# A change to a kernel

A Trainium2 kernel in raw Bass. Each change is traced through the code before it is run; then its result is given, and at the end why.

## The inputs

From the reference program:

~~~python
kernel_name = 'mk_flamingo_gated_d4_seqx_r8_5b54b5'
~~~

The reference program's inputs, by name, type and shape:

~~~text
x: float32 [32, 128, 128]
ctx_2048: float32 [32, 128, 256]
itok_Bx1_68_817: int32 [32, 1]
mask_BxS2_ik0: int32 [32, 128]
mask_BxS2_if0: int32 [32, 128]
g_xattn: float32 [4]
g_ffn: float32 [4]
L0_xattn_b: float32 [128]
L0_ffn_w1_w: float32 [512, 128]
L0_ffn_w1_s: float32 [512]
L0_ffn_w2_w: float32 [512, 128]
L0_ffn_w2_s: float32 [512]
L0_ffn_h1_w: float32 [512, 512]
L0_ffn_h1_s: float32 [512]
L0_ffn_h2_w: float32 [512, 512]
L0_ffn_h2_s: float32 [512]
L0_ffn_w3_w: float32 [128, 512]
L0_ffn_w3_s: float32 [128]
L1_xattn_w_qkv: float32 [384, 128]
L1_xattn_w_proj: float32 [128, 128]
L1_xattn_b_proj: float32 [128]
L1_ffn_g1: float32 [128]
L1_ffn_g2: float32 [128]
L1_ffn_w_down: float32 [128, 64]
L1_ffn_wq: float32 [64, 64]
L1_ffn_wk: float32 [64, 64]
L1_ffn_wv: float32 [64, 64]
L1_ffn_w_up: float32 [64, 128]
L1_ffn_router_w: float32 [128, 8]
L1_ffn_w1: float32 [8, 128, 256]
L1_ffn_w2: float32 [8, 256, 128]
L1_ffn_w3: float32 [8, 128, 256]
L2_xattn_b: float32 [1]
L2_ffn_gamma: float32 [128]
L2_ffn_beta: float32 [128]
L2_ffn_Wg: float32 [8, 128]
L2_ffn_bg: float32 [8]
L2_ffn_W1: float32 [8, 512, 128]
L2_ffn_b1: float32 [8, 512]
L2_ffn_W2: float32 [8, 128, 512]
L2_ffn_b2: float32 [8, 128]
L3_xattn_W_in: float32 [128, 128]
L3_xattn_b_in: float32 [128]
L3_xattn_g_res: float32 [128]
L3_xattn_g_init: float32 [256]
L3_ffn_w_gate: float32 [512, 128]
L3_ffn_w_up: float32 [512, 128]
L3_ffn_w_down: float32 [128, 512]
~~~

## The kernel

This version passes the check below. Parts that the changes do not touch are left out, as marked.

~~~python
from contextlib import ExitStack
import numpy as np
import concourse.bass as bass
from concourse import mybir
F32 = mybir.dt.float32
BF16 = mybir.dt.bfloat16
I32 = mybir.dt.int32
ALU = mybir.AluOpType
ACT = mybir.ActivationFunctionType
AX = mybir.AxisListType
B, S, D = 32, 128, 128
NP = B // 2
NG = B // 4
PVLAG = 2
EPS = 1e-5
COLS = (("L0_xattn_b", 1), ("L2_b", 1), ("w1_s", 4), ("w2_s", 4), ("h1_s", 4), ("h2_s", 4), ("w3_s", 1), ("g1", 1), ("g2", 1),
        ("gamma", 1), ("beta", 1), ("g_res", 1), ("b1", 32))
SMALL = (("w_qkvT", 128, 384), ("w_projT", 128, 128), ("w_down", 128, 64), ("wqk", 64, 128), ("wqk_sw", 64, 128), ("wv", 64, 64),
         ("w_up", 64, 128), ("router_w", 128, 8), ("WgT", 128, 8), ("W_inT", 128, 128))
CST = {}
def by_place(n, d):
    return np.arange(n * d).reshape(n, d).T.reshape(-1)
def const_block():
# ... lines 24 to 27 left out
    def put(name, a):
        CST[name] = (sum(p.shape[1] for p in parts), a.shape[1])
        parts.append(np.ascontiguousarray(a, f))
    put("ident", (j == t).astype(f))
    put("tri", (j <= t).astype(f))
# ... lines 33 to 54 left out
class Queues:
    def __init__(self, nc, ctx):
        self.nc = nc
        self.names = ["pe", "dve", "act", "pool", "sp"]
        self.list = {n: [] for n in self.names}
        self.count = {n: 0 for n in self.names}
        self.sem = {n: ctx.enter_context(nc.semaphore("done_" + n)) for n in self.names}
        self.dsem = {}
        self.dcount = {}
        self.ctx = ctx
    def put(self, eng, fn, waits, inc=True):
        self.list[eng].append((fn, tuple(w for w in waits if w is not None), (self.sem[eng], 1) if inc else None))
        if inc:
            self.count[eng] += 1
        return (self.sem[eng], self.count[eng])
    def dma(self, name, out, in_, waits=(), eng="sp", **kw):
        if name not in self.dsem:
            self.dsem[name] = self.ctx.enter_context(self.nc.semaphore("dma_" + name))
            self.dcount[name] = 0
        self.dcount[name] += 16
        self.list[eng].append((lambda e: e.dma_start(out, in_, **kw), tuple(w for w in waits if w is not None),
                               (self.dsem[name], 16)))
        return (self.dsem[name], self.dcount[name])
    def emit(self, eng, handle):
        seen = {}
        for fn, waits, inc in self.list[eng]:
            for s, v in waits:
                if seen.get(s.name, 0) < v:
                    handle.wait_ge(s, v)
                    seen[s.name] = v
            ins = fn(handle)
            if ins is not None and inc is not None:
                ins.then_inc(*inc)
def build(nc, io, out, cu, stop=99):
    ctx = ExitStack()
    with ctx:
        Q = Queues(nc, ctx)
        def sb(name, shape, dt=F32):
            return ctx.enter_context(nc.sbuf_tensor(name, shape, dt))
        def dve(fn, *w, inc=True):
            return Q.put("dve", fn, w, inc)
        def act(fn, *w):
            return Q.put("act", fn, w)
        def pool(fn, *w):
            return Q.put("pool", fn, (*w, (Q.sem["pool"], Q.count["pool"])))
        def pe(fn, *w, inc=False):
            return Q.put("pe", fn, w, inc)
        PSB = [ctx.enter_context(nc.psum_tensor(f"psb{i}", [128, 512], F32)) for i in (0, 1)]
        PSD = [ctx.enter_context(nc.psum_tensor(f"psd{i}", [128, 1024], F32)) for i in (0, 1)]
        PSB += [PSD[0][:, 0:512], PSD[0][:, 512:1024], PSD[1][:, 0:512], PSD[1][:, 512:1024]]
        PSB += [ctx.enter_context(nc.psum_tensor(f"psb{i}", [128, 512], F32)) for i in (6, 7)]
        PSB = [b[:, :] for b in PSB]
# ... lines 107 to 109 left out
        def C(name):
            o, w = CST[name]
            return cst[:, o:o + w]
        X = sb("X", [128, B, D])
        U = sb("U", [128, B, D])
        WB = sb("WB", [128, 6144])
        WS = sb("WS", [128, 1216])
        Q8 = sb("Q8", [128, 3, 4096], BF16)
        K8 = sb("K8", [128, 3, 4096], BF16)
        KS = sb("KS", [128, 3, 4096], BF16)
        HB = sb("HB", [128, 8, 512])
        AT = sb("AT", [128, 2, 512])
        TT = K8[:, :, :].rearrange("p a b -> p (a b)").bitcast(F32)
# ... lines 123 to 145 left out
        VA = sb("VA", [128, 4, 2 * 144])
        VS = sb("VS", [128, 4, 2 * 144])
        mneg = sb("mneg", [128, 4, 16])
        mres = sb("mres", [128, 16])
        mcb = sb("mcb", [128, 4, 48], BF16)
        mT = sb("mT", [48, 4, 128], BF16)
# ... lines 152 to 154 left out
        LG = sb("LG", [128, B, 8])
        GT = sb("GT", [128, B, 8])
        OE = sb("OE", [128, 2, 512])
        def scratch(name, n=128):
            return nc.dram_tensor(name, [NP, 6, n, 256], BF16, kind="Internal").ap()
# ... lines 160 to 166 left out
        def k_load(p):
            k_raw[p] = Q.dma(f"kin{p % 2}", sp32[:, p % 2, :], io["kT"][:, 256 * p:256 * p + 256], (sp_free[p % 2],))
        cut = (0, 4, 16, 32)
        t_x = []
        def x_load(i):
            t = Q.dma(f"x{i}", X[:, cut[i]:cut[i + 1], :], io["x"][cut[i]:cut[i + 1]].rearrange("b t d -> t b d"))
            t_x.extend([t] * (cut[i + 1] - cut[i]))
# ... lines 174 to 185 left out
        for name, n in COLS:
            col_at[name] = sum(w for nm, w in COLS[:len(col_at)])
        t_cols = Q.dma("cols", cols[:, 0:sum(w for _, w in COLS)], io["cols"])
        def col(name, i=0):
            return cols[:, col_at[name] + i:col_at[name] + i + 1]
        def row_bc(name, k, n=128):
            return io[name].rearrange("(a n) -> a n", a=1)[:, 0:n].broadcast_to([128, n])
# ... lines 193 to 205 left out
        def load_weights():
            nonlocal t_ws
            for name in wb:
                t_wb.append(Q.dma("wb", wb[name], io[name]))
            for name, _, _ in SMALL:
                t_ws = Q.dma("ws", wsm[name], io[name])
            del t_wb[:-1]
# ... lines 213 to 219 left out
        def clear(put, tile, ones):
            t = []
            for p in range(3):
                t1 = put(lambda e, p=p: e.memset(tile[0:96, p, :], 0.0))
                if ones:
                    t1 = put(lambda e, p=p: e.memset(tile[96:128, p, :], 1.0))
                t.append(t1)
            return t
        t_z = [clear(dve, Q8, False), clear(dve, K8, True)]
        t_ones = pool(lambda e: e.memset(VA[:, :, :], 1.0))
        t_ones = pool(lambda e: e.memset(VS[:, :, :], 1.0))
        t_z.append([None] * 3)
        t = dve(lambda e: e.tensor_copy(btmp[:, :], ints[:, 0, :]), t_i)
        t = dve(lambda e: e.tensor_scalar(btmp[:, :], btmp[:, :], C("iota_p"), -1.0, ALU.is_gt, ALU.add), t, t_cst)
# ... lines 234 to 238 left out
        for i in range(2):
            b3 = biasc[:, i, :].rearrange("p (c b) -> p c b", c=3)
            t = dve(lambda e, i=i, b3=b3: e.tensor_copy(b3[:, 0, :], bias[:, i, :]), t)
            t = dve(lambda e, i=i, b3=b3: e.tensor_tensor(btmp[:, :], bias[:, i, :], b3[:, 0, :], ALU.subtract), t)
            t = dve(lambda e, i=i, b3=b3: e.tensor_copy(b3[:, 1, :], btmp[:, :]), t)
            t = dve(lambda e, i=i, b3=b3: e.tensor_tensor(b3[:, 2, :], btmp[:, :], b3[:, 1, :], ALU.subtract), t)
            tp = pe(lambda e, i=i: e.transpose(PSB[7].bitcast(BF16)[0:96, 128 * i:128 * i + 128], biasc[:, i, :], identb[:, :]),
                    t, t_idb, bank_free[7], inc=True)
# ... lines 247 to 249 left out
        st_free = [None] * 4
        turn = [0]
        def norm_in(src, n, waits, eps=EPS, rms=False):
            k = turn[0] % 4
            turn[0] += 1
            for j in range(n):
                t = dve(lambda e, j=j: e.bn_stats(st[:, k, j, :], src[:, j, :]), *waits, st_free[k])
# ... lines 257 to 260 left out
            if rms:
                t = pool(lambda e: e.tensor_tensor(r0, m, m, ALU.mult), t)
                t = pool(lambda e: e.tensor_tensor(r0, r0, v, ALU.add), t)
                t = pool(lambda e: e.tensor_scalar(r0, r0, eps, None, ALU.add), t)
            else:
                t = pool(lambda e: e.tensor_scalar(r0, v, eps, None, ALU.add), t)
            t = pool(lambda e: e.tensor_tensor(r1, r0, C("half")[:, 0:n].unsqueeze(2), ALU.pow), t, t_cst)
            return src, n, k, t, rms
        def norm_out(state, outs, waits=(), width=128, view=lambda a: a):
            src, n, k, t, rms = state
            for j in range(n):
                if rms:
                    t2 = dve(lambda e, j=j: e.tensor_scalar(outs(j), view(src[:, j, 0:width]), rs[:, k, j, 1:2], None, ALU.mult), t, *waits)
                else:
                    t2 = dve(lambda e, j=j: e.tensor_scalar(outs(j), view(src[:, j, :]), mv[:, k, j, 0:1], rs[:, k, j, 1:2],
                                                            ALU.subtract, ALU.mult), t, *waits)
            st_free[k] = t2
            return t2
        def norm(src, n, waits, outs, rms=False):
            return norm_out(norm_in(src, n, waits, rms=rms), outs)
        xn_free = [None, None]
        xT_free = [None, None]
        def turned(k, n, bank, t, scale=None, bcol=None, dst=None, dst_free=None):
            dst = xT[:, k, 0:128 * n] if dst is None else dst
            for j in range(n):
                tp = pe(lambda e, j=j: e.transpose(PSB[bank][:, 128 * j:128 * j + 128], xn[:, k, 128 * j:128 * j + 128],
                                                   C("ident")), t, bank_free[bank], t_cst, inc=(j == n - 1))
            xn_free[k] = tp
            s = 1.0 if scale is None else scale
            bz = 0.0 if bcol is None else bcol
            f = ACT.Identity if bcol is not None else ACT.Copy
            ta = act(lambda e: e.activation(dst, PSB[bank][:, 0:128 * n], f, bias=bz, scale=s), tp, xT_free[k], dst_free, t_cols)
            bank_free[bank] = ta
            return ta
        r32_free = [None, None]
        def split(src, dst, t, free, which):
            eng = (pool, dve)[which]
            r = r32[:, which, :]
            t = eng(lambda e: e.tensor_copy(dst[:, 0, :], src), t, free)
            t = eng(lambda e: e.tensor_tensor(r, src, dst[:, 0, :], ALU.subtract), t, r32_free[which])
            t_src = t
            t = eng(lambda e: e.tensor_copy(dst[:, 1, :], r), t)
            t = eng(lambda e: e.tensor_tensor(dst[:, 2, :], r, dst[:, 1, :], ALU.subtract), t)
            r32_free[which] = t
            return t_src, t
        comp_free = [None] * 4
        comp_turn = [0]
        def split_out(src, t, dests, p, which=0):
# ... lines 309 to 313 left out
            for kind, lo, n, sc in dests:
                for c, (at_, m) in enumerate(((0, 3), (3, 2), (5, 1))):
                    if kind == "q":
                        a = dst[lo:lo + n, 0:m, :]
                    else:
                        a = dst[lo:lo + n, c:c + 1, :].broadcast_to([n, m, 256])
                    td = Q.dma(f"comp{k}", sc[p, at_:at_ + m].rearrange("c p t -> p c t"), a, (t,))
            comp_free[k] = td
            return t_src, td
        def load_rows(tile, name, sc, at_, dh, H, p, waits):
            dst = place(tile, at_, H)
            if dh == 16:
                for par in range(2):
                    src = sc[p].rearrange("c (d h e) t -> (c d) h e t", d=8, e=2)[:, :, par, :]
                    t = Q.dma(f"{name}{at_}", dst[48 * par:48 * par + 48, :].rearrange("r (h t) -> r h t", h=8), src, waits)
                return t
            return Q.dma(f"{name}{at_}", dst[0:6 * dh, :], sc[p].rearrange("c (d h) t -> (c d) (h t)", d=dh), waits)
        def place(tile, at_, H):
            w = 256 * H
            return tile[:, at_ * w // 4096, at_ * w % 4096:at_ * w % 4096 + w]
        def k_split(p):
            sp_free[p % 2], k_in[p] = split_out(sp32[:, p % 2, :], k_raw[p], (("k", 0, 128, sc_k),), p, 1)
            if p + 2 < NP:
                k_load(p + 2)
        x_tok = dict(enumerate(t_x))
        u_tok = {}
        q8_free = t_z[0]
        k8_free = t_z[1]
        ks_free = t_z[2]
        va_free = [t_ones] * 4
        vs_free = [t_ones] * 4
        vr_free = [None] * 3
        pt_free = [None] * 8
        mn_free = [None] * 4
        mcb_free = [None] * 4
        mres_free = [None]
        mT_free = [None] * 4
        rec_free = [None] * 2
        oe_free = [None] * 2
        side = []
        slot_no = [0]
        misc_turn = [0]
        def soon(fn, delay=2):
            side.append((slot_no[0] + delay, fn))
        def run_side(n):
            for _ in range(n):
                for i, (at_, fn) in enumerate(side):
                    if at_ <= slot_no[0]:
                        side.pop(i)
                        fn()
                        break
        def misc():
            misc_turn[0] += 1
            return 6 + misc_turn[0] % 2
        def attention(H, dh, vd, ctx_kb, self_kb, prep, finish, bias_i=None, causal=False):
            R = 48 // H
            LAG = 2 if H == 16 else 4
            nkb = len(ctx_kb) + len(self_kb)
            tiles = [K8] * len(ctx_kb) + [KS] * len(self_kb)
            vts = [VA] * len(ctx_kb) + [VS] * len(self_kb)
            RQ = 96
            per_s = 4 // nkb
            n_s = H // per_s
            n_st = (H // 4) * nkb
            prepped = {}
            ready_m = {}
            chain = {}
            pv_wait = []
            nst = [0]
            for bk in (4, 5):
                bank_free[bk] = dve(lambda e, bk=bk: e.memset(PSB[bk], 0.0), bank_free[bk])
            def vh(vt, p, b2):
                return vt[:, p % 4, 0:2 * H * (vd + 1)].rearrange("p (b h d) -> p b h d", b=2, h=H)[:, b2]
            def head(tile, p, b2, h, rows_):
                return place(tile, p % R, H)[0:rows_, 256 * h + 128 * b2:256 * h + 128 * b2 + 128]
            def s_unit(b, i):
                p, b2 = divmod(b, 2)
                bank = i % 2
                w = [bank_free[bank], *prepped[p]["qk"]]
                extra = bias_i is not None or causal
                for hh in range(per_s):
                    h = i * per_s + hh
                    for kb in range(nkb):
                        o = PSB[bank][:, 128 * (hh * nkb + kb):128 * (hh * nkb + kb) + 128]
                        last = hh == per_s - 1 and kb == nkb - 1
                        t = pe(lambda e, o=o, h=h, kb=kb, st_=(hh == 0 and kb == 0), sp_=not extra: e.matmul(
                            o, head(Q8, p, b2, h, RQ), head(tiles[kb], p, b2, h, RQ), start=st_, stop=sp_,
                            skip_group_check=True), *w, inc=last and not extra)
                        w = []
                if bias_i is not None:
                    t = pe(lambda e: e.matmul(PSB[bank].rearrange("p (h k) -> p h k", h=4), selbb[:, b:b + 1].broadcast_to([96, 128]),
                                              biasT[:, bias_i, :].unsqueeze(1).broadcast_to([96, 4, 128]), start=False, stop=True,
                                              skip_group_check=True), t_biasT, t_cb, inc=True)
                if causal:
                    t = pe(lambda e: e.matmul(PSB[bank].rearrange("p (h k) -> p h k", h=4), identb[:, :],
                                              cnegb[:, 0, :].unsqueeze(1).broadcast_to([128, 4, 128]), start=False, stop=True,
                                              skip_group_check=True), t_cb, inc=True)
                tr = dve(lambda e: e.tensor_reduce(mneg[:, b % 4, i * per_s:(i + 1) * per_s],
                                                   PSB[bank].rearrange("p (h k) -> p h k", h=per_s), AX.X, ALU.max, negate=True),
                         t, mn_free[b % 4])
                bank_free[bank] = tr
                if i == n_s - 1:
                    k = b % 4
                    c3 = mcb[:, k, 0:3 * H].rearrange("p (c h) -> p c h", c=3)
                    mn = mneg[:, b % 4, 0:H]
                    t1 = pool(lambda e: e.tensor_copy(c3[:, 0, :], mn), tr, mcb_free[k])
                    t1 = pool(lambda e: e.tensor_tensor(mres[:, 0:H], mn, c3[:, 0, :], ALU.subtract), t1, mres_free[0])
                    mn_free[b % 4] = t1
                    t1 = pool(lambda e: e.tensor_copy(c3[:, 1, :], mres[:, 0:H]), t1)
                    t1 = pool(lambda e: e.tensor_tensor(c3[:, 2, :], mres[:, 0:H], c3[:, 1, :], ALU.subtract), t1)
                    mres_free[0] = t1
                    chain[b] = t1
                    side.insert(0, (slot_no[0] + 3, lambda: m_turn(b)))
            def m_turn(b):
                p, b2 = divmod(b, 2)
                k = b % 4
                mb = misc()
                o = PSB[mb].bitcast(BF16)[0:3 * H, 0:128]
                t = pe(lambda e: e.transpose(o, mcb[:, k, 0:3 * H], identb[:, :]), chain[b], t_idb, bank_free[mb], inc=True)
                mcb_free[k] = t
                t = act(lambda e: e.activation(mT[0:3 * H, k, :], o, ACT.Copy), t, mT_free[k])
                bank_free[mb] = t
                dst = place(Q8, p % R, H)[96:99, :].rearrange("c (h t) -> c h t", h=H)[:, :, 128 * b2:128 * b2 + 128]
                for c in range(3):
                    t2 = Q.dma(f"m{k}", dst[c:c + 1], mT[c * H:c * H + H, k, :], (t, *prepped[p]["qk"]), eng="act")
                mT_free[k] = t2
                ready_m[b] = t2
            def st_unit(b, i):
                p, b2 = divmod(b, 2)
                G, kb = divmod(i, nkb)
                n = nst[0]
                nst[0] += 1
                bk = 2 + n % 2
                w = [bank_free[bk], ready_m[b]]
                for hh in range(4):
                    h = 4 * G + hh
                    o = PSB[bk][:, 128 * hh:128 * hh + 128]
                    t = pe(lambda e, o=o, h=h, hh=hh: e.matmul(o, head(tiles[kb], p, b2, h, 99), head(Q8, p, b2, h, 99),
                                                              start=(hh == 0), stop=not causal, skip_group_check=True),
                           *w, inc=(hh == 3 and not causal))
                    w = []
                if causal:
                    t = pe(lambda e: e.matmul(PSB[bk].rearrange("p (h k) -> p h k", h=4), identb[:, :],
                                              cnegb[:, 1, :].unsqueeze(1).broadcast_to([128, 4, 128]), start=False, stop=True,
                                              skip_group_check=True), t_cb, inc=True)
                bz = 0.0 if bias_i is None else bias[:, bias_i, b:b + 1]
                slot = n % 8
                te = act(lambda e: e.activation(HB[:, slot, :], PSB[bk], ACT.Exp, bias=bz), t, pt_free[slot], t_bias)
                bank_free[bk] = te
                if b2 == 1 and i == n_st - 1:
                    q8_free[p % R] = t
                    if ctx_kb:
                        k8_free[p % R] = t
                    if self_kb:
                        ks_free[p % R] = t
                return (b, G, kb, slot, te)
            got = {}
            def pv_unit(u):
                b, G, kb, slot, te = u
                got.setdefault((b, G), []).append((kb, slot, te))
                if kb != nkb - 1:
                    return
                p, b2 = divmod(b, 2)
                k = b % 2
                bk = 4 + k
                blocks = got.pop((b, G))
                w = [x[2] for x in blocks] + [*prepped[p]["v"]]
                if G == 0:
                    w.append(bank_free[bk])
                for kb_, slot_, _ in blocks:
                    for hh in range(4):
                        h = 4 * G + hh
                        o = PSB[bk][32 * hh:32 * hh + vd + 1, 128 * G:128 * G + 128]
                        t = pe(lambda e, o=o, h=h, hh=hh, kb_=kb_, slot_=slot_: e.matmul(
                            o, vh(vts[kb_], p, b2)[:, h, :], HB[:, slot_, 128 * hh:128 * hh + 128],
                            start=(kb_ == 0), stop=(kb_ == nkb - 1), skip_group_check=True), *w, inc=(hh == 3))
                        w = []
                    pt_free[slot_] = t
                if G == H // 4 - 1:
                    if b2 == 1:
                        pv_done.add(p)
                        if ctx_kb:
                            va_free[p % 4] = t
                        if self_kb:
                            vs_free[p % 4] = t
                    te = act(lambda e: e.activation(OE[:, k, 0:32 * H], PSB[bk][:, 0:32 * H], ACT.Copy), t, oe_free[k])
                    bank_free[bk] = te
                    soon(lambda: pv_turn(b, te), 2)
            def pv_turn(b, te):
                k = b % 2
                mb = misc()
                for G in range(H // 4):
                    t = pe(lambda e, G=G: e.transpose(PSB[mb][:, 128 * G:128 * G + 128], OE[:, k, 128 * G:128 * G + 128], C("ident")),
                           te, bank_free[mb], inc=(G == H // 4 - 1))
                oe_free[k] = t
                o3 = PSB[mb][:, 0:32 * H].rearrange("p (h d) -> p h d", h=H)
                t = dve(lambda e: e.reciprocal(rec[:, k, 0:H], o3[:, :, vd]), t, rec_free[k])
                t = dve(lambda e: e.tensor_tensor(otmp[:, k, 0:H * vd].rearrange("p (h d) -> p h d", h=H), o3[:, :, 0:vd],
                                                  rec[:, k, 0:H].unsqueeze(2).broadcast_to([128, H, vd]), ALU.mult), t)
                bank_free[mb] = t
                finish(b, k, t)
            coming = {}
            pv_done = set()
            at_ = lambda p: p % R
            def stage(p):
                if len(coming.get(p, ())) > 1:
                    if coming[p][0].__name__ == "vv" and p >= 4 and p - 4 not in pv_done:
                        soon(lambda: stage(p), 1)
                    else:
                        coming[p].pop(0)()
            def copy(p):
                if p >= 4 and p - 4 not in pv_done:
                    soon(lambda: copy(p), 1)
                else:
                    prepped[p]["v"].append(prepped[p].pop("copy")())
            def loaded(p):
                for f in coming[p][:-1]:
                    f()
                prepped[p] = coming.pop(p)[-1]()
                if "copy" in prepped[p]:
                    soon(lambda: copy(p), 4)
            load_step = {p: max(2 * (p - R) + 1 + LAG, 2 * p - 4) for p in range(NP)}
            ahead = [p for p in range(NP) if load_step[p] < 0]
            both = [prep(p, at_) for p in ahead]
            n = len(both[0]) - 1
            for i in range(n + 2 * len(both) - 2):
                for j, fs in enumerate(both):
                    if 0 <= i - 2 * j < n:
                        fs[i - 2 * j]()
            for p, fs in zip(ahead, both):
                coming[p] = fs[-1:]
                loaded(p)
            for tstep in range(B + LAG):
                tasks = []
                if tstep < B:
                    tasks.append([lambda i=i: s_unit(tstep, i) for i in range(n_s)])
                if tstep >= LAG:
                    tasks.append([lambda i=i: ("st", st_unit(tstep - LAG, i)) for i in range(n_st)])
                order = sorted(((i + 0.5) / len(g), gi, f) for gi, g in enumerate(tasks) for i, f in enumerate(g))
                for pp in range(NP):
                    if pp not in ahead and max(0, load_step[pp] - (2 if H == 16 else 4)) == tstep:
                        coming[pp] = prep(pp, at_)
                        gap = max(2, (n_s + n_st) // 5)
                        for i in range(len(coming[pp]) - 1):
                            soon(lambda pp=pp: stage(pp), 1 + i * gap)
                for _, _, f in order:
                    r = f()
                    if r is not None:
                        pv_wait.append(r[1])
                        if len(pv_wait) > PVLAG:
                            pv_unit(pv_wait.pop(0))
                    slot_no[0] += 1
                    run_side(2 if len(side) > 5 else 1)
                for pp in range(NP):
                    if load_step[pp] == tstep:
                        loaded(pp)
            while pv_wait:
                pv_unit(pv_wait.pop(0))
            while side:
                slot_no[0] += 8
                run_side(1)
        def load_v(p):
            k = p % 3
            return Q.dma(f"vr{k}", vraw[:, k, :].rearrange("p (b d) -> p b d", b=2),
                         io["ctx_2048"][2 * p:2 * p + 2, :, 128:256].rearrange("b t d -> t b d"), (vr_free[k],))
        def copy_v(p, H, dh, tv):
            k = p % 3
            dst = VA[:, p % 4, 0:2 * H * (dh + 1)].rearrange("p (n d) -> p n d", d=dh + 1)
            t = dve(lambda e: e.tensor_copy(dst[:, :, 0:dh], vraw[:, k, :].rearrange("p (n d) -> p n d", d=dh)), tv, va_free[p % 4])
            vr_free[k] = t
            return t
        def heads_out(a):
            return a.rearrange("p (h d) -> p h d", h=16)
        def heads_in(a):
            return a.rearrange("p (d h) -> p h d", h=16)
        def prep_ctx(sc, dh, first):
            H = 128 // dh
            def prep(p, at_):
                k = p % 2
                got = {}
                def n1():
                    got["s"] = norm_in(X[:, 2 * p:2 * p + 2, :], 2, (x_tok[2 * p], x_tok[2 * p + 1]))
                def n2():
                    got["n"] = norm_out(got["s"], lambda j: heads_in(xn[:, k, 128 * j:128 * j + 128]), (xn_free[k],), view=heads_out)
                def qT():
                    got["T"] = turned(k, 2, misc(), got["n"], scale=float(np.float32(dh ** -0.5)))
                def parts():
                    xT_free[k], got["q"] = split_out(xT[:, k, 0:256], got["T"], (("q", 0, 128, sc),), p)
                def loads():
                    tk = load_rows(K8, "k8", sc_k, at_(p), dh, H, p, (k_in[p], k8_free[at_(p)]))
                    tq = load_rows(Q8, "q8", sc, at_(p), dh, H, p, (got["q"], q8_free[at_(p)]))
                    tv = load_v(p)
                    return {"qk": [tq, tk], "v": [], "copy": lambda: copy_v(p, H, dh, tv)}
                return [n1, n2, *([lambda: k_split(p)] if first else []), qT, parts, loads]
            return prep
        def finish_add(gi):
            def finish(b, k, t):
                t = dve(lambda e: e.scalar_tensor_tensor(out=X[:, b, :], in0=otmp[:, k, :], scalar=tg[:, gi:gi + 1], in1=X[:, b, :],
                                                         op0=ALU.mult, op1=ALU.add), t, t_tg, x_tok[b])
                x_tok[b] = t
                rec_free[k] = t
            return finish
        ring = [0]
        def bank():
            ring[0] += 1
            return ring[0] % 8
        def group_T(g, src, waits, rms=False, scale=None, bcol=None, dst=None, dst_free=None):
            k = g % 2
            t = norm(src, 4, (*waits, xn_free[k]), lambda j: xn[:, k, 128 * j:128 * j + 128], rms=rms)
            return turned(k, 4, bank(), t, scale=scale, bcol=bcol, dst=dst, dst_free=dst_free)
        def xg(g):
            return [x_tok[4 * g + j] for j in range(4)]
        soon(load_weights, 12)
        attention(16, 8, 8, [0], [], prep_ctx(sc_q[0], 8, True), finish_add(0), bias_i=0)
        def y_turn(src, t, free, g):
            bt = bank()
            for j in range(4):
                t = pe(lambda e, j=j: e.transpose(PSB[bt][:, 128 * j:128 * j + 128], src[:, 128 * j:128 * j + 128], C("ident")), t,
                       bank_free[bt], inc=(j == 3))
            free[g % 2] = t
            return bt, PSB[bt].rearrange("p (b d) -> p b d", b=4), t
        def ffn0():
            t_s3 = dve(lambda e: e.tensor_scalar(col("w3_s"), col("w3_s"), tg[:, 4:5], None, ALU.mult), t_cols, t_tg)
            KF = KS[:, :, :].rearrange("p a b -> p (a b)").bitcast(F32).rearrange("p (n t) -> p n t", t=512)
# ... lines 638 to 642 left out
            def n_(g):
                k = g % 2
                nt[g] = norm(X[:, 4 * g:4 * g + 4, :], 4, (*xg(g), xn_free[k]), lambda j: xn[:, k, 128 * j:128 * j + 128])
            def t_(g):
                xt[g] = turned(g % 2, 4, bank(), nt[g])
            def up(g):
# ... lines 649 to 651 left out
                for m in range(4):
# ... lines 653 to 662 left out
                    bank_free[bb] = at_free[a] = t
                    hid[g].append(t)
                xT_free[k] = tb
            def mix(g, back):
                k = g % 2
                src, dst = space[k][back], space[k][1 - back]
                wname, sname = ("h1T", "h1_s") if not back else ("h2T", "h2_s")
                done, hid[g] = hid[g], []
                free = (hB_free, hA_free)[back]
                for m in range(4):
# ... lines 673 to 679 left out
                    bank_free[ba] = t
                    hid[g].append(t)
                tp = (Q.sem["pe"], Q.count["pe"])
                (hA_free, hB_free)[back][k] = tp
            def down(g):
                k = g % 2
                hA = space[k][0]
                by = bank()
                for c in range(4):
                    t = pe(lambda e, c=c: e.matmul(PSB[by], wb["w3T"][:, 128 * c:128 * c + 128], hA[:, c, :], start=(c == 0), stop=(c == 3)),
                           hid[g][c], bank_free[by], inc=(c == 3))
                hA_free[k] = t
                t = act(lambda e: e.activation(OE[:, k, :], PSB[by], ACT.Copy, scale=col("w3_s")), t, oe_free[k], t_s3)
                bank_free[by] = t
                yt[g] = t
            def add(g):
                bt, P4, t = y_turn(OE[:, g % 2, :], yt[g], oe_free, g)
                t = dve(lambda e: e.tensor_tensor(X[:, 4 * g:4 * g + 4, :], X[:, 4 * g:4 * g + 4, :], P4, ALU.add), t, *xg(g))
                bank_free[bt] = t
                for j in range(4):
                    x_tok[4 * g + j] = t
# ... lines 701 to 721 left out
            for i in range(8):
                pt_free[i] = t
            ks_free[:] = clear(lambda fn: dve(fn, t), KS, True)
        if stop >= 2:
            ffn0()
        pe_after_ffn0 = (Q.sem["pe"], Q.count["pe"])
        def v_out(bank, p, H, dh, t):
            dst = VS[:, p % 4, 0:2 * H * (dh + 1)].rearrange("p (n d) -> p n d", d=dh + 1)
            t = act(lambda e: e.activation(dst[:, :, 0:dh], PSB[bank][:, 0:2 * H * dh].rearrange("p (n d) -> p n d", d=dh), ACT.Copy),
                    t, vs_free[p % 4])
            bank_free[bank] = t
            return t
        oT_free = [None] * 2
        def prep_x1(p, at_):
            k = p % 2
            got = {}
            def n1():
                got["s"] = norm_in(X[:, 2 * p:2 * p + 2, :], 2, (x_tok[2 * p], x_tok[2 * p + 1]))
            def n2():
                got["n"] = norm_out(got["s"], lambda j: xn[:, k, 128 * j:128 * j + 128], (xn_free[k],))
            def n3():
                got["T"] = turned(k, 2, misc(), got["n"])
            def qk():
                mb = misc()
                w = wsm["w_qkvT"]
                pe(lambda e: e.matmul(PSB[mb][:, 0:256], w[:, 0:128], xT[:, k, 0:256], start=True, stop=True), got["T"], t_ws, bank_free[mb])
                t = pe(lambda e: e.matmul(PSB[mb][:, 256:512], w[:, 128:256], xT[:, k, 0:256], start=True, stop=True), inc=True)
                got["ta"] = act(lambda e: e.activation(sp32[:, 0, :], PSB[mb][:, 0:256], ACT.Copy, scale=float(np.float32(8 ** -0.5))), t, sp_free[0])
                got["tb"] = act(lambda e: e.activation(sp32[:, 1, :], PSB[mb][:, 256:512], ACT.Copy), t, sp_free[1])
                bank_free[mb] = got["tb"]
            def parts():
                sp_free[0], got["q"] = split_out(sp32[:, 0, :], got["ta"], (("q", 0, 128, sc_q[1]),), p)
                sp_free[1], got["k"] = split_out(sp32[:, 1, :], got["tb"], (("k", 0, 128, sc_s),), p, 1)
            def vv():
                mb = misc()
                for j in range(2):
                    t = pe(lambda e, j=j: e.matmul(PSB[mb][:, 128 * j:128 * j + 128], xT[:, k, 128 * j:128 * j + 128],
                                                   wsm["w_qkvT"][:, 256:384], start=True, stop=True), got["T"], bank_free[mb], inc=(j == 1))
                xT_free[k] = t
                got["v"] = v_out(mb, p, 16, 8, t)
            def loads():
                tk = load_rows(K8, "k8", sc_k, at_(p), 8, 16, p, (k_in[p], k8_free[at_(p)]))
                tq = load_rows(Q8, "q8", sc_q[1], at_(p), 8, 16, p, (got["q"], q8_free[at_(p)]))
                t2 = load_rows(KS, "ks", sc_s, at_(p), 8, 16, p, (got["k"], ks_free[at_(p)]))
                tv = load_v(p)
                return {"qk": [tq, tk, t2], "v": [got["v"]], "copy": lambda: copy_v(p, 16, 8, tv)}
            return [n1, n2, n3, qk, parts, vv, loads]
        def finish_mm(n, wname, end):
            def finish(b, k, t):
                def turn():
                    mb = misc()
                    tp = pe(lambda e: e.transpose(PSB[mb][0:n, 0:128], otmp[:, k, 0:n], C("ident")), t, bank_free[mb], inc=True)
                    rec_free[k] = tp
                    ta = act(lambda e: e.activation(oT[0:n, k, :], PSB[mb][0:n, 0:128], ACT.Copy), tp, oT_free[k])
                    bank_free[mb] = ta
                    def mul():
                        mb = misc()
                        tm = pe(lambda e: e.matmul(PSB[mb][:, 0:128], oT[0:n, k, :], wsm[wname], start=True, stop=True), ta, t_ws,
                                bank_free[mb], inc=True)
                        oT_free[k] = tm
                        end(b, k, tm, mb)
                    soon(mul)
                soon(turn)
            return finish
        ptmp_free = [None] * 2
        def end_x1(b, k, t, mb):
            t = dve(lambda e: e.tensor_tensor(AT[:, 0, 128 * k:128 * k + 128], PSB[mb][:, 0:128], rows[:, 1, :], ALU.add), t, t_row1,
                    ptmp_free[k])
            bank_free[mb] = t
            t = dve(lambda e: e.scalar_tensor_tensor(out=X[:, b, :], in0=AT[:, 0, 128 * k:128 * k + 128], scalar=tg[:, 1:2], in1=X[:, b, :],
                                                     op0=ALU.mult, op1=ALU.add), t, x_tok[b], t_tg)
            x_tok[b] = ptmp_free[k] = t
        if stop >= 3:
            attention(16, 8, 8, [0], [0], prep_x1, finish_mm(128, "w_projT", end_x1))
        t_m = None
        def load_moe1(t):
            for name, at in (("m1", 0), ("m3", 2048), ("m2", 4096)):
                tt = Q.dma("wb2", WB[:, at:at + 2048], io[name], (t,))
            return tt
        def prep_f1(p, at_):
            k = p % 2
            got = {}
            if p < 3:
                ks_free[p % 3] = pool(lambda e: e.memset(KS[0:64, p % 3, :], 0.0), ks_free[p % 3])
            def n1():
                got["s"] = norm_in(X[:, 2 * p:2 * p + 2, :], 2, (x_tok[2 * p], x_tok[2 * p + 1]))
            def n2():
                t = norm_out(got["s"], lambda j: U[:, 2 * p + j, :])
                u_tok[2 * p] = u_tok[2 * p + 1] = t
                got["s"] = norm_in(U[:, 2 * p:2 * p + 2, :], 2, (t,), rms=True)
            def n3():
                got["n"] = norm_out(got["s"], lambda j: xn[:, k, 128 * j:128 * j + 128], (xn_free[k],))
            def n4():
                got["T"] = turned(k, 2, misc(), got["n"], scale=col("g1"))
            def cc():
                mb = misc()
                t = pe(lambda e: e.matmul(PSB[mb][0:64, 0:256], wsm["w_down"], xT[:, k, 0:256], start=True, stop=True), got["T"], t_ws,
                       bank_free[mb], inc=True)
                xT_free[k] = t
                got["c"] = bank_free[mb] = act(lambda e: e.activation(sp32[0:64, k, :], PSB[mb][0:64, 0:256], ACT.Copy), t, sp_free[k])
            def qk():
# ... lines 823 to 826 left out
                P = PSB[mb].rearrange("p (a b t) -> p a b t", a=2, b=2)
                o = [AT[:, 0, 256 * i:256 * i + 256] for i in range(2)]
                o3 = [x.rearrange("p (b t) -> p b t", b=2) for x in o]
                t1 = dve(lambda e: e.tensor_tensor(o3[0], P[:, 0], C("cos").unsqueeze(1).broadcast_to([128, 2, 128]), ALU.mult), t, ptmp_free[0])
                t1 = dve(lambda e: e.tensor_tensor(o3[1], P[:, 1], C("sin").unsqueeze(1).broadcast_to([128, 2, 128]), ALU.mult), t)
                bank_free[mb] = t1
                t1 = dve(lambda e: e.tensor_tensor(o[0], o[0], o[1], ALU.add), t1)
                got["r"] = t1
            def parts():
                ptmp_free[0], got["q"] = split_out(AT[:, 0, 0:256], got["r"], (("q", 0, 64, sc_f[0]), ("k", 64, 64, sc_f[1])), p)
            def vv():
                mb = misc()
                for j in range(2):
                    t = pe(lambda e, j=j: e.matmul(PSB[mb][:, 64 * j:64 * j + 64], sp32[0:64, k, 128 * j:128 * j + 128], wsm["wv"],
                                                   start=True, stop=True), bank_free[mb], inc=(j == 1))
                sp_free[k] = t
                got["v"] = v_out(mb, p, 16, 4, t)
            def loads():
                tq = load_rows(Q8, "q8", sc_f[0], at_(p), 4, 16, p, (got["q"], q8_free[at_(p)]))
                tk = load_rows(KS, "ks", sc_f[1], at_(p), 4, 16, p, (got["q"], ks_free[at_(p)]))
                return {"qk": [tq, tk], "v": [got["v"]]}
            return [n1, n2, n3, n4, cc, qk, parts, vv, loads]
        def end_f1(b, k, t, mb):
            t = dve(lambda e: e.tensor_tensor(U[:, b, :], PSB[mb][:, 0:128], U[:, b, :], ALU.add), t, u_tok[b])
            bank_free[mb] = u_tok[b] = t
        def set_ones(d):
            for q in range(4):
                for vt, fr in ((VA, va_free), (VS, vs_free)):
                    fr[q] = pool(lambda e, vt=vt, q=q: e.memset(vt[:, q, :], 1.0), fr[q])
        def moe_front(g, rms, wname, scale, bcol, eps_row=None, first=None):
            dst = TT[:, 512 * g:512 * g + 512]
            t = group_T(g, U[:, 4 * g:4 * g + 4, :], [u_tok[4 * g + j] for j in range(4)], rms=rms, scale=scale, bcol=bcol,
                        dst=dst, dst_free=first)
            ba = bank()
            for j in range(4):
                tp = pe(lambda e, j=j: e.matmul(PSB[ba][:, 8 * j:8 * j + 8], TT[:, 512 * g + 128 * j:512 * g + 128 * j + 128], wsm[wname],
                                                start=True, stop=True), t, t_ws, bank_free[ba], inc=(j == 3))
            P = PSB[ba][:, 0:32].rearrange("p (b e) -> p b e", b=4)
            L = LG[:, 4 * g:4 * g + 4, :]
            if eps_row is None:
                tl = dve(lambda e: e.tensor_copy(L, P), tp)
            else:
                tl = dve(lambda e: e.tensor_tensor(L, P, eps_row.unsqueeze(1).broadcast_to([128, 4, 8]), ALU.add), tp, t_rows2)
            bank_free[ba] = tl
            return t, tl
        small = sb("small", [128, 3, 32])
        def gates(t, plus, w):
            big = [HB[:, 4 * i:4 * i + 4, :].rearrange("p a b -> p (a b)").rearrange("p (b i j) -> p b i j", b=32, i=8) for i in range(2)]
            bc = lambda x: x.unsqueeze(2).broadcast_to([128, 32, 8])
            t = dve(lambda e: e.tensor_reduce(small[:, 0, :], LG[:, :, :], AX.X, ALU.max), t)
            t = dve(lambda e: e.tensor_tensor(LG[:, :, :], LG[:, :, :], bc(small[:, 0, :]), ALU.subtract), t)
            t = act(lambda e: e.activation(LG[:, :, :], LG[:, :, :], ACT.Exp), t)
            t = dve(lambda e: e.tensor_reduce(small[:, 0, :], LG[:, :, :], AX.X, ALU.add), t)
# ... lines 880 to 904 left out
        def gate_split(t, w):
            t = dve(lambda e: e.tensor_copy(G3[:, :, 0, :], GT[:, :, :]), t, *w)
            t = dve(lambda e: e.tensor_tensor(gr[:, :, :], GT[:, :, :], G3[:, :, 0, :], ALU.subtract), t)
            t = dve(lambda e: e.tensor_copy(G3[:, :, 1, :], gr[:, :, :]), t)
            return dve(lambda e: e.tensor_tensor(G3[:, :, 2, :], gr[:, :, :], G3[:, :, 1, :], ALU.subtract), t)
        def gate_rows(g, t_gate):
            k = g % 2
            bt = bank()
            for j in range(4):
                t = pe(lambda e, j=j: e.transpose(PSB[bt].bitcast(BF16)[0:24, 128 * j:128 * j + 128],
                                                  G3[:, 4 * g + j].rearrange("p c e -> p (c e)"), identb[:, :]), t_gate, bank_free[bt], inc=(j == 3))
            gs_tok[g] = bank_free[bt] = act(lambda e: e.activation(gS[:, k, :], PSB[bt].bitcast(BF16)[0:24, 0:512], ACT.Copy), t, gS_free[k])
        def moe_back(g, ex, hid, w2, t_hid, hid_free, y_tok):
            k = g % 2
            by, bg = bank(), bank()
            n = len(hid)
            for c in range(n):
                t = pe(lambda e, c=c: e.matmul(PSB[by], w2(ex, c), hid[c], start=(c == 0), stop=(c == n - 1)), t_hid[c], bank_free[by],
# ... lines 923 to 932 left out
            YT = xT[:, k, :]
# ... lines 934 to 938 left out
            bank_free[by] = t
            t = pool(lambda e: e.tensor_tensor(YT, YT, OE[:, i, :], ALU.add), t, y_tok)
            tmp_free[i] = t
            return t
        def moe_end(g, gi, t):
            b = 4 * g
            bt, P4, t = y_turn(xT[:, g % 2, :], t, yt_free, g)
            t = dve(lambda e: e.tensor_tensor(U[:, b:b + 4, :], P4, U[:, b:b + 4, :], ALU.add), t, *[u_tok[b + j] for j in range(4)])
            bank_free[bt] = t
            t = dve(lambda e: e.scalar_tensor_tensor(out=X[:, b:b + 4, :], in0=U[:, b:b + 4, :], scalar=tg[:, gi:gi + 1], in1=X[:, b:b + 4, :],
                                                     op0=ALU.mult, op1=ALU.add), t, t_tg, *xg(g))
            for j in range(4):
                x_tok[b + j] = u_tok[b + j] = t
        def moe(gi, up, nc_, w2, init, t_gate):
# ... lines 953 to 956 left out
            for n in range(8 * NG + 1):
# ... lines 958 to 963 left out
                if prev:
                    pg, pex, hid, th, freed = prev
                    if pex == 0:
                        y = init(pg) if init else None
                    y = moe_back(pg, pex, hid, w2, th, freed, y)
                    if pex == 7:
# ... lines 970 to 976 left out
        if stop >= 4:
# ... lines 978 to 981 left out
            for g in range(NG):
                tt, tl = moe_front(g, True, "router_w", col("g2"), None, first=k8w[g % 3] if g else k8w[0])
            t_gate = gate_split(gates(tl, None, pt_free), comp_free)
            chunk_free = [t_gate] * 8
            at_free = [ptmp_free[0], ptmp_free[1]]
            def up1(g, ex):
                hid, th = [], []
                for c in range(2):
# ... lines 990 to 1000 left out
                    bank_free[bb] = at_free[c] = t
                    hid.append(HB[:, slot, :])
                    th.append(t)
                def freed(tok):
                    for c in range(2):
                        chunk_free[(2 * ex + c) % 8] = tok
                return hid, th, freed
            moe(5, up1, 2, lambda x, c: WB[:, 4096 + 256 * x + 128 * c:4096 + 256 * x + 128 * c + 128], None, t_gate)
        if stop >= 5:
            t_pe = (Q.sem["pe"], Q.count["pe"])
            t_ks = [Q.dma("w2", KS[:, :, :].rearrange("p a b -> p (a b)").bitcast(F32)[:, 0:4096], io["W2T"], tuple(ks_free))]
            t = pool(lambda e: e.memset(K8[96:128, :, :], 1.0), t_pe)
            k8_free[:] = [t] * 6
            q8_free[:] = [t_pe] * 6
            pt_free[:] = [t_pe] * 8
            set_ones(16)
            attention(8, 16, 16, [0], [], prep_ctx(sc_q[3], 16, False), finish_add(2), bias_i=1)
        rows2 = sb("rows2", [128, 8])
        b2 = sb("b2", [8, 128])
        if stop >= 6:
# ... lines 1021 to 1026 left out
            for g in range(NG):
                t = norm(X[:, 4 * g:4 * g + 4, :], 4, xg(g), lambda j, g=g: U[:, 4 * g + j, :])
                for j in range(4):
                    u_tok[4 * g + j] = t
                tt, tl = moe_front(g, False, "WgT", col("gamma"), col("beta"), eps_row=rows2[:, :], first=t if g else k8w[0])
            t_gate = gate_split(gates(tl, 1e-8, pt_free), comp_free)
            chunk_free = [t_gate] * 8
            gT = sp32[0:8, :, :].rearrange("p a b -> p (a b)")
            gT_free = [t_gate]
            def init2(g):
                bt, by = bank(), bank()
                for j in range(4):
                    t = pe(lambda e, j=j: e.transpose(PSB[bt][0:8, 128 * j:128 * j + 128], GT[:, 4 * g + j, :], C("ident")), t_gate,
                           bank_free[bt], inc=(j == 3))
                t = act(lambda e: e.activation(gT, PSB[bt][0:8, :], ACT.Copy), t, gT_free[0])
                bank_free[bt] = t
                t = pe(lambda e: e.matmul(PSB[by], b2[:, :], gT, start=True, stop=True), t, t_b2, bank_free[by], inc=True)
                gT_free[0] = t
                t = act(lambda e: e.activation(xT[:, g % 2, :], PSB[by], ACT.Copy), t, yt_free[g % 2])
                bank_free[by] = t
                return t
            def up2(g, ex):
                hid, th = [], []
                for c in range(4):
# ... lines 1051 to 1057 left out
                    bank_free[ba] = t
                    hid.append(HB[:, slot, :])
                    th.append(t)
                def freed(tok):
                    for c in range(4):
                        chunk_free[(4 * ex + c) % 8] = tok
# ... lines 1064 to 1066 left out
        if stop >= 7:
# ... lines 1068 to 1080 left out
            EB = Q8[:, 0, 0:4096].rearrange("p (b t) -> p b t", b=32)
# ... lines 1082 to 1091 left out
            CX = HB[:, 0:4, :].rearrange("p a b -> p (a b)").rearrange("p (n b d) -> p n b d", n=2, b=4)
            UP, DD = HB[:, 4, :], HB[:, 5, :]
            GM, UN = HB[:, 6, :], HB[:, 7, :]
            cx_free, up_free, dd_free, gm_free, un_free = [t_pe] * 2, [t_pe], [t_pe], [t_pe], [t_pe]
            def depool(g):
# ... lines 1097 to 1118 left out
                for j in range(4):
                    o = slice(128 * j, 128 * j + 128)
                    pe(lambda e, o=o: e.matmul(PSB[b2_][:, o], GM[:, o], DD[:, o], start=True, stop=False), t_gm, t_dd, bank_free[b2_])
                    t = pe(lambda e, o=o: e.matmul(PSB[b2_][:, o], xT[:, k, o], wsm["W_inT"], start=False, stop=True), t_h, inc=(j == 3))
                dd_free[0] = gm_free[0] = xT_free[k] = t
                A4 = AT[:, 0, :].rearrange("p (b d) -> p b d", b=4)
# ... lines 1125 to 1133 left out
        MAGIC = 12582912.0
# ... lines 1135 to 1160 left out
            def quant(src, am, inv, dst, tmp, t, w):
                t = dve(lambda e: e.tensor_scalar(am, am, 1e-5, None, ALU.max), t)
                t = dve(lambda e: e.reciprocal(inv, am), t)
                t_s = dve(lambda e: e.tensor_scalar(am, inv, 127.0, None, ALU.mult), t)
                t = dve(lambda e: e.tensor_scalar(tmp, src, am, MAGIC, ALU.mult, ALU.add), t_s)
                t = dve(lambda e: e.tensor_scalar(dst, tmp, -MAGIC, 127.0, ALU.add, ALU.min), t, *w)
                ti = dve(lambda e: e.reciprocal(inv, am), t_s)
                return t, ti
# ... lines 1169 to 1237 left out
        t_o = Q.dma("out", out.rearrange("b t d -> t b d"), X[:, :, :], tuple(x_tok[b] for b in range(B)))
        Q.put("sp", lambda e: None, (t_o,), inc=False)
        blk = ctx.enter_context(nc.Block())
        blk.sync(lambda e: Q.emit("sp", e))
        blk.tensor(lambda e: Q.emit("pe", e))
        blk.vector(lambda e: Q.emit("dve", e))
        blk.scalar(lambda e: Q.emit("act", e))
        blk.gpsimd(lambda e: Q.emit("pool", e))
def layout(inputs):
    n = {k: np.asarray(v) for k, v in inputs.items()}
    c = np.ascontiguousarray
    def kT(w, k):
        return c(w.T.reshape(k, 128, w.shape[0]).transpose(1, 0, 2)).reshape(128, -1)
    def per_part(v):
        return c(v.reshape(-1, 128).T)
# ... lines 1253 to 1288 left out
def kernel(**inputs):
    import concourse.bacc as _bacc
    from concourse.bass_utils import run_bass_kernel_spmd as _run
    nc = _bacc.Bacc("TRN2", target_bir_lowering=False, num_devices=1)
    block, cu = const_block()
    arrays = {f"in_{k}": v for k, v in {**layout(inputs), "cst": block}.items()}
    io = {k[3:]: nc.dram_tensor(k, v.shape, mybir.dt.from_np(v.dtype), kind="ExternalInput").ap() for k, v in arrays.items()}
    out = nc.dram_tensor("out", (B, S, D), F32, kind="ExternalOutput").ap()
    build(nc, io, out, cu)
    r = _run(nc, [arrays], core_ids=[0])
    return r.results[0]["out"]
~~~

## The check

Each version is built for the chip and then run in the instruction-level simulator with its race detector on. The run must end, and the outputs must be finite and agree with the reference within bounds. A version can fail by a data race, a semaphore race, a deadlock, NaN or inf, wrong values, a read of memory that it has not written, or a refusal by the build. The simulator fills memory that was never written with NaN and refuses most reads of bytes that still belong to an earlier tile.

## Change 1, to the kernel above

~~~diff
--- before.py
+++ after.py
@@ -416,11 +416,11 @@
                     k = b % 4
                     c3 = mcb[:, k, 0:3 * H].rearrange("p (c h) -> p c h", c=3)
                     mn = mneg[:, b % 4, 0:H]
-                    t1 = pool(lambda e: e.tensor_copy(c3[:, 0, :], mn), tr, mcb_free[k])
-                    t1 = pool(lambda e: e.tensor_tensor(mres[:, 0:H], mn, c3[:, 0, :], ALU.subtract), t1, mres_free[0])
+                    t1 = dve(lambda e: e.tensor_copy(c3[:, 0, :], mn), tr, mcb_free[k])
+                    t1 = dve(lambda e: e.tensor_tensor(mres[:, 0:H], mn, c3[:, 0, :], ALU.subtract), t1, mres_free[0])
                     mn_free[b % 4] = t1
-                    t1 = pool(lambda e: e.tensor_copy(c3[:, 1, :], mres[:, 0:H]), t1)
-                    t1 = pool(lambda e: e.tensor_tensor(c3[:, 2, :], mres[:, 0:H], c3[:, 1, :], ALU.subtract), t1)
+                    t1 = dve(lambda e: e.tensor_copy(c3[:, 1, :], mres[:, 0:H]), t1)
+                    t1 = dve(lambda e: e.tensor_tensor(c3[:, 2, :], mres[:, 0:H], c3[:, 1, :], ALU.subtract), t1)
                     mres_free[0] = t1
                     chain[b] = t1
                     side.insert(0, (slot_no[0] + 3, lambda: m_turn(b)))
@@ -498,7 +498,7 @@
                             vs_free[p % 4] = t
                     te = act(lambda e: e.activation(OE[:, k, 0:32 * H], PSB[bk][:, 0:32 * H], ACT.Copy), t, oe_free[k])
                     bank_free[bk] = te
-                    soon(lambda: pv_turn(b, te), 2)
+                    soon(lambda: pv_turn(b, te), 4)
             def pv_turn(b, te):
                 k = b % 2
                 mb = misc()
@@ -531,7 +531,7 @@
                     f()
                 prepped[p] = coming.pop(p)[-1]()
                 if "copy" in prepped[p]:
-                    soon(lambda: copy(p), 4)
+                    soon(lambda: copy(p), n_s + n_st)
             load_step = {p: max(2 * (p - R) + 1 + LAG, 2 * p - 4) for p in range(NP)}
             ahead = [p for p in range(NP) if load_step[p] < 0]
             both = [prep(p, at_) for p in ahead]
@@ -780,8 +780,8 @@
                                 bank_free[mb], inc=True)
                         oT_free[k] = tm
                         end(b, k, tm, mb)
-                    soon(mul)
-                soon(turn)
+                    soon(mul, 3)
+                soon(turn, 4)
             return finish
         ptmp_free = [None] * 2
         def end_x1(b, k, t, mb):
~~~

### Trace

1. The diff, hunk by hunk.
- Hunk 1, `s_unit`: four instructions that split `mneg` into `mcb` (bf16, three parts) through `mres` move from `pool` to `dve`. The tokens in `mn_free`, `mres_free` and `chain` now count `done_dve`.
- Hunk 2, `pv_unit`: `pv_turn` is put in `side` with delay 4, was 2. It reads `OE[:, k]`, writes `rec`, `otmp` and bank 6 or 7.
- Hunk 3, `loaded`: `copy(p)` gets delay `n_s + n_st`, was 4. It writes `VA[:, p % 4]` and fills `prepped[p]["v"]`.
- Hunk 4, `finish_mm`: `mul` has delay 3 and `turn` delay 4, both were 2. They touch `otmp`, `oT`, banks 6 and 7.

2. Hunk 1, ordering lost with the engine. `pool()` adds a wait on the last Pool instruction; `dve()` adds none. The Trainium skill (VectorE page) says that the pipeline drain does not make a same-engine read-after-write safe. Is each link in the chain waited for?
- Copy to `c3[:, 0, :]` waits `tr`, the last `tensor_reduce` of this `b`. Earlier reduces of that `b` have lower counts on the same in-order queue.
- The subtract into `mres` waits `t1` for `c3[:, 0, :]`.
- The copy to `c3[:, 1, :]` waits for the subtract; the last subtract waits for that copy.
Every read-after-write carries an explicit count.

3. Overwrites in hunk 1. `mres` is shared by all `b`: its next writer waits `mres_free[0]`, the previous fourth instruction, which is the last reader. `mneg[:, b % 4]` is rewritten by a reduce that waits `mn_free[b % 4]`, the subtract. `mcb[:, k]` waits `mcb_free[k]`, the PE transpose in `m_turn(b-4)`. Is that token always set in time? `m_turn` is inserted at the front of `side`, due 3 slots later; the shortest four steps are the four two-slot steps at the start of H=8, 8 slots, and `b=4` comes after them. So it is emitted before. `m_turn` waits `chain[b]`, now a DVE count, before PE reads `mcb`.

4. Operand rules for hunk 1. All operands are in SBUF and start at partition 0, so the two-input quadrant hang does not apply. The same forms, fp32 minus bf16 into fp32 or bf16, already run on DVE for `biasc`. Values stay the same three-part split. Names `c3`, `mn`, `mres` are unchanged.

5. Could DVE now deadlock, since it waits for PE inside its FIFO? Each token names an instruction already put in a list when the wait is made (`put` returns the present count, `dma` the present total). All five lists are therefore consistent with one global order, and the earliest unfinished instruction can always proceed. The new waits keep that property.

6. Hunk 3 carries the sharpest question: `pv_unit` takes `[*prepped[p]["v"]]` when it is traced. If `copy` has not run by then, the wait is missing and the matmul reads `VA` early.
First attention, H=16, nkb=1: `n_s`=4, `n_st`=4, delay 8. R=3, LAG=2, `load_step`=2p-3, so p=0 and 1 are ahead, with copies due at slot_no 8. Steps 0 and 1 have 4 slots each. The side list begins with `load_weights` (12), then copy 0, copy 1, then stages. At slot_no 8 copy 0 is the first due item, since `m_turn(1)` is due at 10. Both are out by slot_no 9 or 10. In step 2 the order is s0 st0 s1 st1 s2 st2, and the third st unit, at slot 13, makes the first `pv_unit`. Copy 0 precedes it.

7. Second attention, nkb=2: `n_s`=8, `n_st`=8, delay 16. Steps 0 and 1 are 8 slots each; copies are due at relative slot_no 16, at the head of the list apart from `m_turn`. The first `pv_unit` call comes at slot 21 and returns for kb=0; the one with matmuls is at slot 23. Both copies precede it.
Middle pair, p=5: loaded at the end of step 7, due at the end of step 8, used at b=10, whose st units are in step 12. `pv_done` for p-4=1 needs b=3, st step 5, pv end in step 6, so no poll is needed. Last pair, p=15: loaded after step 27, used in step 32.
H=8: `n_s + n_st` = 2+2 = 4, the old number.

8. Does the later copy leave `vr_free[p % 3]` stale for `load_v(p)`? `load_v(3)` is traced at the end of step 3; copy 0 went out around the end of step 1. In general copy p-3 is due at the end of step 2p-8 and the load is at 2p-3. For H=8 the timing of copy is as before apart from queueing behind other items.

9. Hunk 2: `OE[:, k]` is rewritten at the end of b+2, with `oe_free[k]` read at that trace point. `pv_turn(b)` must be out before it.
H=16: ends are 16 or 32 slots apart in the middle. Tail for nkb=1, counting from step 32 as slot 0: b=29 ends at slot 1, due at 5; b=31 ends in the drain at slot_no 8. There are service chances from slot_no 5 to 8, and no stages remain by then.
H=8 is tightest: 4 slots a step, so ends are 8 apart. With an end at T, the turn is due at T+4 and may be served from T+4 through T+8, five calls before the deadline.

10. Can backlog use those five calls in H=8? Over 8 slots: 4 stages (delays 1, 3, 5, 7), 2 `m_turn`, 2 `pv_turn`, one copy with a few polls. Later additions go behind `pv_turn`, except one `m_turn`. `run_side(2 if len(side) > 5 else 1)` doubles the service when the list grows. At the even step start four new stages bring it above 5. The start has 12 stage items for p=2, 3, 4, but the first pv end is in step 5, after steps served at two per slot. At most a handful of older items stand ahead, most drained in the four slots before the due time. In the H=8 tail (steps 32 to 35) each step has 2 slots: b=29 ends in step 34 and b=31 in the drain after step 35. With step 34 as slots 0 and 1, b=29's T=1, due 5, while b=31's end comes at slot_no 4, from `while pv_wait`. That reverses the bound taken above for the tail.

11. Step 10 needs its tail redone with LAG=4. B=32: tstep runs to 35; steps 32 to 35 hold st units of b=28 to 31, 2 slots each. Let step 32 start at slot 0. `pv_unit` for the last G of b runs when two more units follow.
- b=28: units at slots 0, 1; last G run at slot 3. Turn due at 7.
- b=29: units at 2, 3; run at slot 5. Turn due at 9.
- b=30: units at 4, 5; run at slot 7, before slot_no becomes 8. It reads `oe_free[0]` at slot_no 7.
`pv_turn(28)` is due at 7, and the `run_side` after slot 6 has slot_no 7, so it can run just before. The item ahead, `pv_turn(27)`, was appended at slot 1 of step 32 (b=27 has its units in step 31, last G run at slot 1), due at 5, served after slot 4.
- b=31: units at 6, 7; its last G runs in `while pv_wait`, at slot_no 8. That traces the act into `OE[:, 1, 0:256]` with `oe_free[1]` as it stands. `pv_turn(29)` was appended at slot 5, due at 9. The last `run_side` in the loop has slot_no 8, and 9 <= 8 is false. So `pv_turn(29)` is not yet emitted.

12. What follows: `te = act(... OE[:, k, ...] ..., t, oe_free[k])` for b=31 waits, through `oe_free[k]`, only `pv_turn(27)`'s transposes. It overwrites `OE[:, 1]` while `pv_turn(29)`, traced afterwards in `while side`, reads that buffer on PE. PE has the b=31 pv matmuls ahead of those transposes, and the act waits only for those matmuls, so nothing makes the act wait for the transposes. The transposes wait `te` of b=29 only, so write and read are unordered. With delay 2 the turn was due at 7 and ran in the loop.

13. Consequence in values: `pv_turn(29)` may transpose b=31's result and give wrong rows in X[:, 29]. Hunk 4: `turn` and `mul` have 16-slot spacing and FIFO in the drain; `turn(29)` precedes `pv_turn(31)` in the list. H=8 uses `finish_add`, so hunk 4 does not act there.

14. Weighing: hunks 1, 3 and 4 close. Hunk 2 leaves the last odd batch of the H=8 attention with an unordered write and read of `OE[:, 1, 0:256]`, fixed when the lists are built. The forecast is a data race, reported by the race detector before any comparison of values.

Verdict before the run: it fails with a data race (chance of passing: 6 in 100).

### Result

The version failed with a data race.

~~~text
RaceCondition: Single-core race (core 0)
WRITE(OE) without proper synchronization with prior op READ(OE) which is PE instruction #9325, but this WRITE is only synchronized with PE instructions through #9324.
Prior Instruction I-12669 :  PE Matmult wait:S[done_dve]>=2707 out=[dt.float32@psb6_set:[[512, 128], [1, 128]]] in=[dt.float32@cst_set:[[1289, 128], [1, 128]], dt.float32@OE_set+512:[[1024, 128], [1, 128]]] start_tensor_calc=True stop_tensor_calc=True is_transpose=True tile_size=(128, 128) tile_position=(0, 0) 
Current Instruction I-25931 : ACT Activation wait:S[done_pe]>=2823 out=[dt.float32@OE_set+512:[[1024, 128], [1, 256]]] in=[dt.float32@psd1_set+512:[[1024, 128], [1, 256]], 0, 1, 0] func=ActivationFunctionType.Copy  update:S[done_act]++1
~~~

## Trying a fix

Steps 11 and 12 found it: ACT I-25931, the b=31 write of `OE+512` from bank 5, waits for `done_pe` 2823, PE through #9324; PE #9325, I-12669 into `psb6`, is the first transpose of `pv_turn(29)`, traced later. The turn must be traced before that write takes `oe_free[k]`.

~~~diff
--- before.py
+++ after.py
@@ -469,4 +469,5 @@
                 return (b, G, kb, slot, te)
             got = {}
+            late = {}
             def pv_unit(u):
                 b, G, kb, slot, te = u
@@ -497,7 +498,9 @@
                         if self_kb:
                             vs_free[p % 4] = t
+                    late.pop(b - 2, lambda: None)()
                     te = act(lambda e: e.activation(OE[:, k, 0:32 * H], PSB[bk][:, 0:32 * H], ACT.Copy), t, oe_free[k])
                     bank_free[bk] = te
-                    soon(lambda: pv_turn(b, te), 4)
+                    late[b] = lambda: pv_turn(b, te)
+                    soon(lambda: late.pop(b, lambda: None)(), 4)
             def pv_turn(b, te):
                 k = b % 2
~~~

The delay stays 4, but a turn still outstanding when `OE[:, k]` is needed again is issued first, once only, so `oe_free[k]` names its transposes. They wait only on tokens already issued, so no cycle arises; bank 6 or 7 is still guarded by `bank_free`. The side entry left behind does nothing. The remaining risk is another missed token in a later phase, hidden by this failure; hunks 1, 3 and 4 appear closed. Chance of passing: 90 in 100.

The patched version passed the check.

The pass confirms the repair in the simulator's check; the patched version was not run on a chip. The patch cures the fault: `late.pop(b - 2, ...)` traces an outstanding turn before `oe_free[k]` is read, whatever the schedule. In the H=8 tail it cuts the added delay short for b=29 alone, since b=31's write must wait for that turn. Hunks 1, 3 and 4 passed together with it, and no run tested one alone.

## Why change 1 failed

Rule, from the code: a token read at trace time covers only the readers already traced. `oe_free[k]` is taken when the activation is put in its list, so a turn still waiting in `side` is not covered. Delay 2 made b=29's turn due at 7, inside the loop, and that protected the passing kernel. A chip is exposed too: the Trainium skill's architecture overview says that engines synchronise only through semaphores. Wrong values there were not run.

The trace in hindsight. The forecast before the run was right, and steps 11 and 12 decided it. Recounted, step 9's H=8 bound (ends 8 apart, five calls) does not hold in the tail, where b=27 and b=29 end at slots 1 and 5; the end of step 10 takes it back. Step 12 says that the transposes wait `te` of b=29 only. They also wait `bank_free[mb]`, the `done_dve` wait in the message, which does not order them against the write. Step 13's 16-slot spacing is that of nkb=1 before its tail; with nkb=2 it is 32. The patched version keeps all four hunks, with the DVE split, the copy delay `n_s + n_st` and the longer `turn` and `mul` delays, and its pass supports steps 2 to 8 and the part of step 13 on hunk 4 in the simulator. Step 10's backlog bound for the middle of H=8 is an estimate, not a count. The pass does not test it, because the guard would issue a late turn there as well. The wrong rows in step 13 were not run.

To carry over. When a deferred reader's delay grows in a scheme that takes free-tokens at trace time, recount the drain with the smallest steps: each reader must be traced before the next writer of its buffer picks up the token.
